# A change to a kernel

A Trainium2 kernel in raw Bass. Each change is traced through the code before it is run; then its result is given, and at the end why.

## The inputs

From the reference program:

~~~python
kernel_name = 'mk_seq_preln_d1_jaxref_r4_6a69b6'
~~~

The reference program's inputs, by name, type and shape:

~~~text
L0_attn_x: float32 [2, 1024, 512]
L0_attn_w_qkv: float32 [512, 1536]
L0_attn_w_out: float32 [512, 512]
L0_attn_decay_param: float32 [16]
L0_ffn_gate_w: float32 [512, 8]
L0_ffn_w_gate: float32 [8, 512, 352]
L0_ffn_w_up: float32 [8, 512, 352]
L0_ffn_w_down: float32 [8, 352, 512]
L0_ffn_sw_gate: float32 [512, 704]
L0_ffn_sw_up: float32 [512, 704]
L0_ffn_sw_down: float32 [704, 512]
~~~

## The kernel

This version passes the check below. Parts that the changes do not touch are left out, as marked.

~~~python
from contextlib import ExitStack
import concourse.bass as bass
from concourse import mybir
P = 128
F32 = mybir.dt.float32
F32R = mybir.dt.float32r
F16 = mybir.dt.float16
BF16 = mybir.dt.bfloat16
I32 = mybir.dt.int32
U32 = mybir.dt.uint32
ALU = mybir.AluOpType
ACT = mybir.ActivationFunctionType
# ... lines 13 to 18 left out
def preln_decay_attention_moe(nc, x, w_qkv, w_out, decay, gate_w, w_gate, w_up, w_down,
                              sw_gate, sw_up, sw_down, out):
    B, S, D = x.shape
    T = B * S
# ... lines 23 to 25 left out
    KC = D // P
    NT = T // P
    BLK = 512
    TPB = BLK // P
    NB = T // BLK
# ... lines 31 to 33 left out
    FC = (F + P - 1) // P
# ... lines 35 to 43 left out
    with ExitStack() as ctx:
        def sb(name, shape, dt=F32, stack=ctx):
            return stack.enter_context(nc.sbuf_tensor(name, shape, dt))
        def psum(name, shape, dt=F32, stack=ctx):
            return stack.enter_context(nc.psum_tensor(name, shape, dt))
# ... lines 49 to 87 left out
        wo_h = asb("wo_h", [P, KC, D], F32R)
        wo_l = asb("wo_l", [P, KC, D], F32R)
# ... lines 90 to 114 left out
        at_l = asb("at_l", [P, 2, KC, BLK], F32R)
        den = asb("den", [P, BLK])
        at_h = asb("at_h", [P, KC, BLK], F32R)
# ... lines 118 to 189 left out
        turn = psum("turn", [P, KC, P], stack=pa)
        RING = 5
        ring = [psum(f"ring{i}", [P, BLK], stack=pa) for i in range(RING)]
        ps_den = psum("ps_den", [P, BLK], stack=pa)
# ... lines 194 to 204 left out
        names = """wk0 wk1 wk2 wk3 wk4 wk5 wk6 wk7 w_in0 w_in1 w_in2 w_hi w_lo consts dec_in dec_e dec_1 dec_ok gw_in
            xl0 xl1 xs0 xs1 stat1 var1 veps1 rstd1 xn1 turned1 hi1 lo1 k_mm v_mm q_mm k_act q_act
            phik_s kv_s sk_s skv_s carry_s phiq_s qk_s num_s den_mm den_max rden_s ex_mm a_s ah_s
            al_s out_mm xr0 xr1 x2_s stat2 var2 veps2 rstd2_s norm2_s hi2_s xn2_s xg0 xg1 gw_sq_s gw_mm gw_set
# ... lines 209 to 214 left out
        blocks = range(NB)
        chunks = range(KC)
# ... lines 217 to 228 left out
        shared_raw = [shared[:, GAP + at:GAP + at + (DN if m // HALVES == 2 else GU)]
                      for m, at in enumerate(shared_at[:-1])] + [last_raw[:, :]]
        shared_done = [shared[:, at:at + raw.shape[1]].bitcast(F16) for at, raw in zip(shared_at, shared_raw)]
        assert shared_at[-1] + GAP == HALVES * EXPERT
        pieces = [(E, m // HALVES, m % HALVES, raw, done) for m, (raw, done) in enumerate(zip(shared_raw, shared_done))]
        SHARED_PIECES = len(pieces)
        pieces += [(e, kind, 0, routed_raw[:, e, at:at + n], routed_done[:, e, 2 * at:2 * (at + n)])
                   for e in range(E) for kind, (at, n) in enumerate(((GATE_AT, GU), (UP_AT, GU), (DOWN_AT, DN)))]
# ... lines 237 to 261 left out
        def turned_x(t):
            return ps_den[:, :].rearrange("p (k q) -> p k q", k=KC) if t < TPB and t % 2 else turn[:, :, :]
        NORM_STEP = 1
        SPLIT_STEP = 9
        assert NT * 2 * E <= 512 and NORM_STEP + SHARED_PIECES < 2 * KC < SPLIT_STEP <= NB * KC - SHARED_PIECES
# ... lines 267 to 270 left out
        release = []
        def bank(eng, freed_by, value):
            m = len(release)
            if m >= RING:
                eng.wait_ge(*release[m - RING])
            release.append((s[freed_by], value))
            return ring[m % RING]
# ... lines 278 to 293 left out
        def _(pe):
            def split_product(ps, pairs):
                steps = []
                for (ah, al), (bh, bl) in pairs:
                    steps += [(ah, bh), (ah, bl), (al, bh)]
                for i, (a, b) in enumerate(steps):
                    ins = pe.matmul(ps, a, b, start=(i == 0), stop=(i == len(steps) - 1))
                return ins
            def column_norms(m):
                w = pieces[m][3]
                pe.wait_ge(s["fold_s"], m + 1)
                if m:
                    pe.wait_ge(s["max_s"], m)
                n = w.shape[1] // 4
                for k in range(2):
                    ins = pe.matmul(norms_of(m), ones_h[:, :], squares[:, k * n:(k + 1) * n],
                                    start=(k == 0), stop=(k == 1))
                ins.then_inc(s["norm_mm"], 1)
            turned = []
            def turn_free():
                if turned:
                    pe.wait_ge(*turned[-1])
            def turn_x1(t):
                pe.wait_ge(s["xn1"], t + 1)
                if t >= TPB:
                    turn_free()
                elif t >= 2:
                    pe.wait_ge(s["lo1"], t - 1)
                turned.append((s["lo1"], t + 1))
                for k in chunks:
                    ins = pe.transpose(turned_x(t)[:, k, :], xn[:, k * P:(k + 1) * P], ident[:, :])
                ins.then_inc(s["turned1"], 1)
            def gate_norms():
                pe.wait_ge(s["over_0"], 1)
                pe.wait_ge(s["gw_sq_s"], 1)
                pe.matmul(ps_gate[:, 0:KC * E], ones_h[:, :], gw_sq[:, :], start=True, stop=True).then_inc(s["gw_mm"], 1)
            def project(n, c, z):
                if n == 0 and c == 0:
                    pe.wait_ge(s["w_lo"], KC * {1: 1, 2: 2, 0: 3}[z])
                i = n * KC + c
                name, freed = {0: ("q", "q_act"), 1: ("k", "k_act"), 2: ("v", "kv_s")}[z]
                items[(n, c, name)] = len(release)
                ps = bank(pe, freed, i + 1)
                pairs = []
                for k in chunks:
                    cols = slice(z * D + c * P, z * D + (c + 1) * P)
                    pairs.append(((wq_h[:, k, cols], wq_l[:, k, cols]), (xnT_h[:, n % 2, k, :], xnT_l[:, n % 2, k, :])))
                split_product(ps[:, :], pairs).then_inc(s[name + "_mm"], 1)
            def sum_heads(n, c):
                i = n * KC + c
                if i == 1:
                    pe.wait_ge(s["consts"], 2)
                pe.wait_ge(s["qk_s"], i + 1)
                if n and c == 1:
                    pe.wait_ge(s["den_max"], n)
# ... lines 349 to 360 stand in the diff
                    pe.wait_ge(s["a_s"], (NB - 1) * KC + c + 1)
                return ps
            def expand(n):
                pe.wait_ge(s["rden_s"], n + 1)
                for c in chunks:
                    if n < NB - 1:
                        items[(n, c, "ex")] = len(release)
                        ps = bank(pe, "a_s", n * KC + c + 1)
                    else:
                        ps = last_bank(c, "a_s", 0)
                    rows = slice(DH * c, DH * (c + 1))
# ... lines 372 to 378 stand in the diff
                    items[(n, j, "out")] = len(release)
                    ps = bank(pe, "x2_s", n * TPB + j + 1)
# ... lines 381 to 388 stand in the diff
                    pe.wait_ge(s["max_s"], SHARED_PIECES)
                pe.wait_ge(*tile_sem("xg", t))
                xg = xg_even if t % 2 == 0 else xg_odd
                at = 2 * E * t
                for k in chunks:
                    pe.matmul(ps_gate[:, at:at + 2 * E], xg[:, k, :], gw_hl[:, k, :], start=(k == 0), stop=False)
                for k in chunks:
                    ins = pe.matmul(ps_gate[:, at:at + E], xg[:, KC + k, :], gw_hl[:, k, 0:E], start=False,
                                    stop=(k == KC - 1))
                ins.then_inc(s["gate_mm"], 1)
            x_halves = lambda b: [xT[:, b, h * KC:(h + 1) * KC] for h in range(2)]
            def product(ps, a, w, n, start, stop):
                steps = [(i, j, k) for k in range(n) for i, j in ((0, 0), (0, 1), (1, 0))]
                for q, (i, j, k) in enumerate(steps):
                    ins = pe.matmul(ps, a[i][:, k, :], w(j, k), start=(start and q == 0),
                                    stop=(stop and q == len(steps) - 1))
                return ins
            def gate_product(u, t, tb, w, first=False):
                pe.wait_ge(s[f"xin{tb}"], 8 * (t - tb) + 16)
                if not first:
                    pe.wait_ge(s["silu_s"], u)
                product(ps_g[:, 0:F], x_halves(tb), w, KC, True, True).then_inc(s["g_mm"], 1)
            def up_product(u, tb, w, first=False):
                if not first:
                    pe.wait_ge(s["hid_s"], u)
                product(ps_u[:, 0:F], x_halves(tb), w, KC, True, True).then_inc(s["u_mm"], 1)
            def turn_hidden(u, first=False):
                pe.wait_ge(s["hid_s"], u + 1)
                if not first:
                    pe.wait_ge(s["hidT_s"], u)
                for c, col in enumerate(FCOL):
                    ins = pe.transpose(turn_h[:, c, :], hid[:, col:col + P], ident[:, :])
                ins.then_inc(s["turned_h"], 1)
            def down_product(u, t, w, start, stop, first=False):
                pe.wait_ge(s["hidT_s"], u + 1)
                if start and not first:
                    pe.wait_ge(s["y_s"], t)
                ins = product(ps_y[:, :], [hidT[:, h] for h in range(2)], w, FC, start, stop)
                if stop:
                    ins.then_inc(s["y_mm"], 1)
            halfword = lambda w, j, n, at, m: w[:, j * n + at:j * n + at + m]
            def shared_gu(kind, half):
                def chunk(j, k):
                    at = (k % 2) * HALVES * F + half * F
                    return halfword(shared_done[HALVES * kind + k // 2], j, GU, at, F)
                return chunk
            def shared_unit(half):
                return shared_gu(0, half), shared_gu(1, half)
            def shared_down(half):
                return lambda j, c: halfword(shared_done[HALVES * 2 + half], j, DN, c * D, D)
            def routed_unit(r):
# ... lines 440 to 457 left out
            for n in blocks:
                def before(step, *args):
                    if n:
                        step(n - 1, *args)
                def logits_of(j):
                    if n >= 2:
                        gate((n - 2) * TPB + j)
                def norm_step(i):
                    if 0 <= i - 1 - NORM_STEP < SHARED_PIECES:
                        column_norms(i - 1 - NORM_STEP)
                def next_x(j):
                    if n + 1 < NB:
                        turn_x1((n + 1) * TPB + j)
                pe.wait_ge(s["lo1"], (n + 1) * TPB)
                project(n, 0, K)
                before(sum_heads, KC - 1)
                project(n, 0, V)
                norm_step(n * KC)
                project(n, 0, Q)
                project(n, 1, K)
                if n == 0:
                    gate_norms()
                logits_of(0)
                project(n, 1, V)
                norm_step(n * KC + 1)
                before(expand)
                project(n, 1, Q)
                logits_of(1)
                project(n, 2, K)
                next_x(0)
                project(n, 2, V)
                logits_of(2)
                sum_heads(n, 1)
                norm_step(n * KC + 2)
                next_x(1)
                project(n, 2, Q)
                next_x(2)
                logits_of(3)
                before(output, 0)
                project(n, 3, K)
                next_x(3)
                before(output, 1)
                project(n, 3, V)
                norm_step(n * KC + 3)
                before(output, 2)
                project(n, 3, Q)
                before(output, 3)
            ring_use = lambda b: max(m for m in range(len(release)) if m % RING == b)
            before_last = (NB - 2) * TPB
            last = (NB - 1) * TPB
            sum_heads(NB - 1, KC - 1)
            pe.wait_ge(s["split_s"], SHARED_PIECES)
            pe.wait_ge(*release[ring_use(0)])
            gate_w, up_w = shared_unit(0)
            gate_product(0, 0, 0, gate_w, True)
# ... lines 513 to 532 stand in the diff
                t, half = u // 2, u % 2
                t_next = (u + 1) // 2
                if u + 1 < HALVES * NT:
                    gate_w, up_w = shared_unit(1 - half)
                else:
                    pe.wait_ge(s["split_s"], len(pieces) - 1)
                    pe.wait_ge(s["tables_s"], 1)
                    gate_w, up_w = routed_unit(0)
                gate_product(u + 1, t_next, t_next % 2, gate_w)
                turn_hidden(u)
                up_product(u + 1, t_next % 2, up_w)
                if u == 1:
                    gate(last + 1)
                if u == 2:
                    gate(last + 2)
                    gate(last + 3)
                if norm_unit(u - 1) is not None:
                    column_norms(norm_unit(u - 1))
                if u == RANK_UNIT:
                    rank_tokens()
                for m in table_choices(u - 1):
                    table_product(m, start=m == 0, stop=m == TOPK * NT - 1)
                down_product(u, t, shared_down(half), half == 0, half == 1, t == 0)
            def job_step(r, b, ahead=2):
                u = HALVES * NT + r
                if ahead >= 1:
                    gate_w, up_w = routed_unit(r + 1)
                    gate_product(u + 1, NT + r + 1, 1 - b, gate_w)
                turn_hidden(u)
                if ahead >= 1:
                    up_product(u + 1, 1 - b, up_w)
                e = pe.value_load(job_e[0:1, bass.ds(r, 1)], min_val=0, max_val=E - 1)
                down_product(u, NT + r, lambda j, c: routed_done[:, e, down_at(j, c):down_at(j, c) + D], True, True)
            pe.wait_ge(s["split_s"], len(pieces))
            with pe.Fori(0, (JOBS - 3) // 2) as i:
                job_step(2 * i, 0)
                job_step(2 * i + 1, 1)
            job_step(JOBS - 3, 0)
            job_step(JOBS - 2, 1, ahead=1)
            job_step(JOBS - 1, 0, ahead=0)
        @block.sync
        def _(sp):
            def load_x(t):
                if t >= TPB:
                    sp.wait_ge(s["xn1"], t - 1)
                sp.dma_start(x_rows(t), xf[t * P:(t + 1) * P, :]).then_inc(x_loaded(t)[0], 16)
            def load_res(t):
                if t >= 2:
                    sp.wait_ge(s["x2_s"], t - 1)
                else:
                    sp.wait_ge(s["xn1"], TPB)
                sp.dma_start(x_res[:, t % 2, :], xf[t * P:(t + 1) * P, :]).then_inc(s[f"xr{t % 2}"], 16)
            def store_tile(t):
                sp.wait_ge(s["x2_s"], t + 1)
# ... lines 587 to 637 left out
            for n in range(NB + 2):
                for j in (0, 1):
                    if n and n + 1 < NB:
# ... lines 641 to 645 left out
                if n + 1 < NB:
# ... lines 647 to 649 left out
                if n + 1 < NB:
                    load_x((n + 1) * TPB + 3)
                if n == NB - 1:
                    turn_tile(0)
                    turn_tile(1)
                for j in (0, 1):
                    if 1 <= n <= NB:
                        store_tile((n - 1) * TPB + j)
                        turn_rows((n - 1) * TPB + j)
                if n == NB:
# ... lines 660 to 673 left out
        def _(pool):
            step = [0]
            def const(ins):
                step[0] += 1
                ins.then_inc(s["cst_a"], 1)
# ... lines 679 to 687 left out
            def rstd_of(mv, ve, rs, gate, value, got, done, by=1.0):
                pool.wait_ge(s[gate], value)
# ... lines 690 to 714 left out
            for n in range(NB + 2):
# ... lines 716 to 718 left out
                if n + 1 < NB:
                    for t in range(TPB):
                        rstd_1((n + 1) * TPB + t)
                for t in (0, 1):
                    if 1 <= n <= NB:
# ... lines 724 to 768 left out
            for t in range(NT - AHEAD + 1):
                for u in (2 * t, 2 * t + 1):
                    if norm_unit(u) is not None:
# ... lines 772 to 777 left out
            for r in range(AHEAD):
                gather(r)
                if r == 0:
                    for u in range(2 * (NT - AHEAD + 1), HALVES * NT):
                        if norm_unit(u) is not None:
# ... lines 783 to 790 left out
        def _(act):
# ... lines 792 to 797 left out
            def hi_w(m):
                act.wait_ge(*raw_in(m))
                act.copy(part_of(m, wq_h, wo_h), raw(m)).then_inc(s["w_hi"], 1)
            def phi_parts(n, c, which):
                i = n * KC + c
                item = k_item if which == 0 else q_item
                act.wait_ge(s["k_mm" if which == 0 else "q_mm"], i + 1)
                if i:
                    act.wait_ge(s["phik_s" if which == 0 else "num_s"], i)
                z = ring[item(n, c) % RING]
                act.activation(exp_z[:, which, :], z[:, :], ACT.Exp)
                act.activation(relu_z[:, which, :], z[:, :], ACT.Relu)\
                    .then_inc(s["k_act" if which == 0 else "q_act"], 1)
            def hi_a(n, c):
                i = n * KC + c
                act.wait_ge(s["a_s"], i + 1)
                if n:
                    act.wait_ge(s["out_mm"], n * TPB)
                act.copy(at_h[:, c, :], num[:, n % 2, c, :]).then_inc(s["ah_s"], 1)
            def hi_2(t):
                act.wait_ge(s["norm2_s"], t + 1)
                if t >= 2:
                    act.wait_ge(s[f"xn2_out{t % 2}"], 16 * (t // 2))
                    act.wait_ge(s[f"xg{t % 2}"], 16 * (t // 2))
                act.copy(xn2_hl[:, t % 2, 0:D], xn2[:, :]).then_inc(s["hi2_s"], 1)
            def square(m):
# ... lines 824 to 827 left out
                elif x < E and kind == 0:
                    act.wait_ge(s[f"w{x}"], 16 * 4)
                elif x == 0 and kind == 2:
# ... lines 831 to 855 left out
            def gate_silu(u, by, first=False):
                act.wait_ge(s["g_mm"], u + 1)
                if not first:
                    act.wait_ge(s["hid_s"], u)
                act.activation(silu[:, :], ps_g[:, 0:F], ACT.Silu, scale=by).then_inc(s["silu_s"], 1)
            def upper_hidT(u, first=False):
                act.wait_ge(s["turned_h"], u + 1)
                act.copy(hidT[:, 0], turn_h[:, 0:FC, :]).then_inc(s["hidTh_s"], 1)
            def move_y(t, b, first=False):
                act.wait_ge(s["y_mm"], t + 1)
                if not first:
                    act.wait_ge(s[f"yo{b}"], 8 * (t - b))
                act.activation(y_job[:, b, :], ps_y[:, :], ACT.Copy, scale=y_scale[:, E:E + 1])\
                    .then_inc(s["y_s"], 1)
            def piece_step(i):
                if i < KC:
                    hi_w(QKV_PARTS + i)
                if 0 <= i - NORM_STEP < SHARED_PIECES:
                    square(i - NORM_STEP)
                if 0 <= i - SPLIT_STEP < SHARED_PIECES:
                    upper(i - SPLIT_STEP)
            for n in blocks:
                def rows_before(j, ago):
                    if n >= ago:
                        hi_2((n - ago) * TPB + j)
                phi_parts(n, 0, 0)
                rows_before(1, 2)
                phi_parts(n, 0, 1)
                rows_before(2, 2)
                piece_step(n * KC)
                phi_parts(n, 1, 0)
                rows_before(3, 2)
                if n:
                    for c in chunks:
                        hi_a(n - 1, c)
                phi_parts(n, 1, 1)
                piece_step(n * KC + 1)
                if n == 0:
                    hi_gate()
                phi_parts(n, 2, 0)
                def next_x(j):
                    if n + 1 < NB:
                        hi_x((n + 1) * TPB + j)
                next_x(0)
                next_x(1)
                phi_parts(n, 2, 1)
                next_x(2)
                piece_step(n * KC + 2)
                phi_parts(n, 3, 0)
                next_x(3)
                rows_before(0, 1)
                phi_parts(n, 3, 1)
                piece_step(n * KC + 3)
# ... lines 909 to 923 stand in the diff
            upper_hidT(1)
            hi_2(last + 3)
            move_y(0, 0, first=True)
            for u in range(2, HALVES * NT):
                t, half = u // 2, u % 2
                if u + 1 < HALVES * NT:
                    gate_silu(u + 1, shared_by)
                else:
                    act.wait_ge(s["tables_s"], 2)
                    gate_silu(u + 1, job_silu[:, 0:1])
                upper_hidT(u)
                for e in range(1, E):
                    if u == max(3 * (e - 1), 4):
                        act.wait_ge(s["over_0"], 2)
                        load_expert(act, e)
                for m in split_pieces(u):
                    upper(m)
                if norm_unit(u) is not None:
                    square(norm_unit(u))
                if u == 3:
                    act.wait_ge(s["rt_exp_in"], 1)
                    act.activation(tab_a[:, :, :], tab_a[:, :, :], ACT.Exp).then_inc(s["rt_exp"], 1)
                if half == 1:
                    move_y(t, t % 2, first=t < 2)
            def job_step(r, b, ahead=2):
                u = HALVES * NT + r
                if ahead >= 1:
                    gate_silu(u + 1, job_silu[:, bass.ds(r + 1, 1)])
                upper_hidT(u)
            with act.Fori(0, (JOBS - 3) // 2) as i:
                job_step(2 * i, 0)
                job_step(2 * i + 1, 1)
            job_step(JOBS - 3, 0)
            job_step(JOBS - 2, 1, ahead=1)
            job_step(JOBS - 1, 0, ahead=0)
        @block.vector
        def _(dve):
            loc = [0]
            def link(ins):
                loc[0] += 1
                ins.then_inc(s["d_route"], 1)
                dve.wait_ge(s["d_route"], loc[0])
            def stats_x(t):
                b = t % 2
                dve.wait_ge(*x_loaded(t))
                if t >= 2:
                    dve.wait_ge(s["xn1"], t - 1)
                dve.bn_stats(stats[:, b, :], x_rows(t)).then_inc(s["stat1"], 1)
                dve.wait_ge(s["stat1"], t + 1)
                dve.bn_aggr(mean_var[:, b, :], stats[:, b, :]).then_inc(s["var1"], 1)
            def norm_x(t):
# ... lines 975 to 984 left out
                dve.wait_ge(s["hi1"], t + 1)
                dve.tensor_tensor(xnT_l[at], turned_x(t), xnT_h[at].bitcast(F32), ALU.subtract)\
                    .then_inc(s["lo1"], 1)
            def lo_w(m):
                dve.wait_ge(s["w_hi"], m + 1)
                dve.tensor_tensor(part_of(m, wq_l, wo_l), raw(m), part_of(m, wq_h, wo_h).bitcast(F32), ALU.subtract)\
                    .then_inc(s["w_lo"], 1)
            def states(n, c):
                i = n * KC + c
                dcol = dec[:, c:c + 1].broadcast_to([P, BLK])
                if i:
                    for name in ("kv_s", "sk_s", "skv_s", "qk_s", "num_s"):
                        dve.wait_ge(s[name], i)
                    dve.wait_ge(s["carry_s"], 2 * i)
                dve.wait_ge(s["k_act"], i + 1)
                dve.scalar_tensor_tensor(out=run_k[:, :], in0=exp_z[:, 0, :], scalar=1.0, in1=relu_z[:, 0, :],
                                         op0=ALU.min, op1=ALU.add).then_inc(s["phik_s"], 1)
                dve.wait_ge(s["phik_s"], i + 1)
                dve.wait_ge(s["v_mm"], i + 1)
                dve.tensor_tensor(run_kv[:, :], run_k[:, :], ring[v_item(n, c) % RING][:, :], ALU.mult)\
                    .then_inc(s["kv_s"], 1)
                start = n % BPS == 0
                if not start:
                    dve.wait_ge(s["carry_s"], 2 * (i - KC + 1))
                dve.tensor_tensor_scan(run_k[:, :], dcol, run_k[:, :], 0.0 if start else carry[:, 0, c:c + 1],
                                       ALU.mult, ALU.add).then_inc(s["sk_s"], 1)
                dve.wait_ge(s["kv_s"], i + 1)
                dve.tensor_tensor_scan(run_kv[:, :], dcol, run_kv[:, :], 0.0 if start else carry[:, 1, c:c + 1],
                                       ALU.mult, ALU.add).then_inc(s["skv_s"], 1)
            def query(n, c):
                i = n * KC + c
                dve.wait_ge(s["q_act"], i + 1)
                phi_q = relu_z[:, 1, :]
                dve.scalar_tensor_tensor(out=phi_q, in0=exp_z[:, 1, :], scalar=1.0, in1=phi_q,
                                         op0=ALU.min, op1=ALU.add).then_inc(s["phiq_s"], 1)
                dve.wait_ge(s["sk_s"], i + 1)
                dve.tensor_copy(carry[:, 0, c:c + 1], run_k[:, BLK - 1:BLK]).then_inc(s["carry_s"], 1)
                dve.wait_ge(s["phiq_s"], i + 1)
                if i >= 2:
                    dve.wait_ge(s["den_mm"], i - 1)
                dve.tensor_tensor(qk[:, c % 2, :], phi_q, run_k[:, :], ALU.mult).then_inc(s["qk_s"], 1)
                dve.wait_ge(s["skv_s"], i + 1)
                dve.tensor_copy(carry[:, 1, c:c + 1], run_kv[:, BLK - 1:BLK]).then_inc(s["carry_s"], 1)
                if n >= 2:
                    dve.wait_ge(s["out_mm"], (n - 1) * TPB)
                dve.tensor_tensor(num[:, n % 2, c, :], phi_q, run_kv[:, :], ALU.mult).then_inc(s["num_s"], 1)
            def denominators(n):
                dve.wait_ge(s["den_mm"], (n + 1) * KC)
                if n:
                    dve.wait_ge(s["ex_mm"], n * KC)
                dve.tensor_scalar(den[:, :], ps_den[:, :], DEN_EPS, None, ALU.max).then_inc(s["den_max"], 1)
# ... lines 1036 to 1057 stand in the diff
                if t >= 2:
                    dve.wait_ge(s[f"x2_out{b}"], 16 * (t // 2))
                    dve.wait_ge(s["norm2_s"], t - 1)
# ... lines 1061 to 1066 stand in the diff
                dve.bn_aggr(mean_var2[:, b, :], stats2[:, b, :]).then_inc(s["var2"], 1)
            def norm_2(t):
                b = t % 2
                dve.wait_ge(s["var2"], t + 1)
                dve.wait_ge(s["rstd2_s"], t + 1)
                if t:
                    dve.wait_ge(s["xn2_s"], t)
                dve.tensor_scalar(xn2[:, :], x2[:, b, :], mean_var2[:, b, 0:1], rstd2[:, b:b + 1],
                                  ALU.subtract, ALU.mult).then_inc(s["norm2_s"], 1)
            def lo_2(t):
                dve.wait_ge(s["hi2_s"], t + 1)
                hl = xn2_hl[:, t % 2, :]
                dve.tensor_tensor(hl[:, D:2 * D], xn2[:, :], hl[:, 0:D], ALU.subtract).then_inc(s["xn2_s"], 1)
            def rest_hidT(u):
                dve.wait_ge(s["hidTh_s"], u + 1)
                dve.tensor_tensor(hidT[:, 1], turn_h[:, 0:FC, :], hidT[:, 0], ALU.subtract).then_inc(s["hidT_s"], 1)
            def hidden(u, by, first=False):
                dve.wait_ge(s["silu_s"], u + 1)
                dve.wait_ge(s["u_mm"], u + 1)
                if not first:
                    dve.wait_ge(s["turned_h"], u)
                dve.scalar_tensor_tensor(out=hid[:, :], in0=ps_u[:, 0:F], scalar=by, in1=silu[:, :],
                                         op0=ALU.mult, op1=ALU.mult).then_inc(s["hid_s"], 1)
            setn = [0]
            def set_link(ins):
                setn[0] += 1
                ins.then_inc(s["d_set"], 1)
                dve.wait_ge(s["d_set"], setn[0])
            def fold(m):
                half = pieces[m][3].shape[1] // 2
                dve.wait_ge(s["square_s"], m + 1)
                dve.tensor_tensor(squares[:, 0:half], squares[:, 0:half], squares[:, half:2 * half], ALU.add)\
                    .then_inc(s["fold_s"], 1)
            def column_max(m):
                x, kind, h, w, done = pieces[m]
                to = part_max[:, kind, h:h + 1] if x == E else col_max[:, x, kind:kind + 1]
                dve.wait_ge(s["norm_mm"], m + 1)
                dve.tensor_reduce(to, norms_of(m), AX_X, ALU.max).then_inc(s["max_s"], 1)
            def set_scales(x, n):
                dve.wait_ge(s["max_s"], SHARED_PIECES + 3 * (n - 1))
                big, he, sc, un = col_max[:, x, :], half_exp[:, x, :], scale[:, x, :], unscale[:, x, :]
                bits = lambda ap: ap.bitcast(I32)
                if x == E:
                    set_link(dve.tensor_tensor(big, part_max[:, :, 0], part_max[:, :, 1], ALU.add))
                set_link(dve.tensor_scalar(big, big, 2.0 ** -120, None, ALU.max))
                set_link(dve.tensor_scalar(he, bits(big), 24, None, ALU.arith_shift_right))
                set_link(dve.tensor_scalar(bits(un), he, 50, None, ALU.add))
                set_link(dve.tensor_scalar(bits(un), bits(un), 1 << 23, None, ALU.mult))
                set_link(dve.tensor_scalar(bits(sc), bits(un), -1, (127 + 127) << 23, ALU.mult, ALU.add))
                dve.tensor_scalar(silu_scale[:, x:x + 1], un[:, 0:1], 1.0 / LN_SCALE, None, ALU.mult)
                dve.tensor_scalar(hid_scale[:, x:x + 1], sc[:, 0:1], HID_SCALE / LN_SCALE, None, ALU.mult)
# ... lines 1118 to 1154 left out
            def gate_scale():
                bits = lambda ap: ap.bitcast(I32)
                steps = [0]
                def gw_link(ins):
                    steps[0] += 1
                    ins.then_inc(s["gw_set"], 1)
# ... lines 1161 to 1172 left out
            for n in blocks:
# ... lines 1174 to 1176 left out
                def tile_before(step, j, ago=1):
                    if n >= ago:
                        step((n - ago) * TPB + j)
                def next_x(step, j):
                    if n + 1 < NB:
# ... lines 1182 to 1186 left out
                    if 0 <= m < SHARED_PIECES:
                        column_max(m)
                    if 0 <= m + 1 < SHARED_PIECES:
                        fold(m + 1)
                    if m == SHARED_PIECES - 1:
                        set_scales(E, 1)
                def split_step(i):
                    if 0 <= i - SPLIT_STEP < SHARED_PIECES:
                        split(i - SPLIT_STEP)
                before(denominators)
                states(n, 0)
                tile_before(lo_2, 1, 2)
                tile_before(norm_2, 2, 2)
                tile_before(residual, 3, 2)
                query(n, 0)
                tile_before(lo_2, 2, 2)
                max_step(n * KC)
                next_x(stats_x, 0)
                next_x(stats_x, 1)
                tile_before(norm_2, 3, 2)
                states(n, 1)
                if n == 0:
                    gate_scale()
                next_x(norm_x, 0)
                tile_before(lo_2, 3, 2)
                before(divide)
                split_step(n * KC)
                query(n, 1)
                max_step(n * KC + 1)
                before(lo_a)
                next_x(lo_x, 0)
                next_x(norm_x, 1)
                next_x(stats_x, 2)
                states(n, 2)
                next_x(lo_x, 1)
                next_x(norm_x, 2)
                next_x(stats_x, 3)
                next_x(lo_x, 2)
                next_x(norm_x, 3)
                split_step(n * KC + 1)
                query(n, 2)
                if n == 0:
                    lo_gate()
                max_step(n * KC + 2)
                next_x(lo_x, 3)
                tile_before(residual, 0)
                states(n, 3)
                tile_before(norm_2, 0)
                tile_before(residual, 1)
                split_step(n * KC + 2)
                tile_before(lo_2, 0)
# ... lines 1238 to 1264 stand in the diff
            residual(t + 7)
            lo_2(t + 6)
            norm_2(t + 7)
            rest_hidT(1)
            lo_2(t + 7)
            hidden(2, shared_by)
            wide = lambda ap: ap.unsqueeze(2).broadcast_to([P, NT, E])
            def softmax_in():
                dve.wait_ge(s["gate_mm"], NT)
                both = ps_gate[:, 0:NT * 2 * E].rearrange("p (t e) -> p t e", e=2 * E)
                dve.tensor_scalar(logits[:, :, :], both[:, :, E:2 * E], logit_un[:, 0:1], None, ALU.mult)\
                    .then_inc(s["logit_s"], 1)
                stores_done(dve)
                dve.wait_ge(s["logit_s"], 1)
                link(dve.scalar_tensor_tensor(out=logits[:, :, :], in0=both[:, :, 0:E], scalar=logit_un[:, 0:1],
                                              in1=logits[:, :, :], op0=ALU.mult, op1=ALU.add))
                link(dve.tensor_reduce(row_a[:, :], logits[:, :, :], AX_X, ALU.max))
                dve.tensor_tensor(tab_a[:, :, :], logits[:, :, :], wide(row_a[:, :]), ALU.subtract)\
                    .then_inc(s["rt_exp_in"], 1)
            def softmax_out():
                dve.wait_ge(s["rt_exp"], 1)
                link(dve.tensor_reduce(row_a[:, :], tab_a[:, :, :], AX_X, ALU.add))
                link(dve.reciprocal(row_b[:, :], row_a[:, :]))
                link(dve.tensor_tensor(score[:, :, :], tab_a[:, :, :], wide(row_b[:, :]), ALU.mult))
            def best_two():
                for t in range(NT):
                    ins = dve.max(top[:, t, :], score[:, t, :])
                link(ins)
            def best_experts():
                for t in range(NT):
                    ins = dve.max_index(top_i[:, t, :], top[:, t, :], score[:, t, :])
                link(ins)
            def picks():
                dve.wait_ge(s["cst_b"], 1)
                link(dve.tensor_scalar(choice_w[:, :, :], top[:, :, 0:TOPK].rearrange("p t k -> p k t"), PICK_SCALE,
                                       None, ALU.mult))
                dve.tensor_copy(entry[:, :, 0], token_1[:, :, :].rearrange("p k t -> p (k t)"))
                weights = choice_w[:, :, :].rearrange("p k t -> p (k t)")
                link(dve.tensor_copy(entry[:, :, 1], weights))
                dve.tensor_tensor(entry[:, :, 2], weights, entry[:, :, 1], ALU.subtract)
                link(dve.tensor_copy(top_f[:, :, :], top_i[:, :, 0:TOPK].rearrange("p t k -> p k t")))
                over_t = iota_e[:, :].unsqueeze(1).broadcast_to([P, NT, E])
                for k in range(TOPK):
                    ins = dve.tensor_tensor(pick[:, k], wide(top_f[:, k, :]), over_t, ALU.is_equal)
                link(ins)
                dve.tensor_tensor(picked[:, :, :], pick[:, 0], pick[:, 1], ALU.add).then_inc(s["picked_s"], 1)
            def first_slots():
                dve.wait_ge(s["route_mm"], 2)
                totals = ps_rank[:, P:2 * P].rearrange("p (t e) -> p e t", e=E)
                link(dve.tensor_copy(count[:, :, :], totals))
                flat = lambda ap: ap.rearrange("p e t -> p (e t)")
# ... lines 1316 to 1389 left out
            for u in range(2, HALVES * NT):
                rest_hidT(u)
                if u + 1 < HALVES * NT:
                    hidden(u + 1, shared_by)
                else:
                    hidden(u + 1, job_hid[:, 0:1])
                if 2 * FIRST_TABLE <= u <= 2 * LAST_TABLE and u % 2 == 0:
                    one_hots(u // 2 - FIRST_TABLE)
                if norm_unit(u - 1) is not None:
# ... lines 1399 to 1406 left out
            def job_step(r, b, ahead=2):
                rest_hidT(HALVES * NT + r)
                if ahead >= 1:
                    hidden(HALVES * NT + r + 1, job_hid[:, bass.ds(r + 1, 1)])
# ... lines 1411 to 1419 left out
def kernel(**inputs):
# ... lines 1421 to 1430 left out
    B, S, D = inputs['L0_attn_x'].shape
# ... lines 1432 to 1435 left out
~~~

## The check

Each version is built for the chip and then run in the instruction-level simulator with its race detector on. The run must end, and the outputs must be finite and agree with the reference within bounds. A version can fail by a data race, a semaphore race, a deadlock, NaN or inf, wrong values, a read of memory that it has not written, or a refusal by the build. The simulator fills memory that was never written with NaN and refuses most reads of bytes that still belong to an earlier tile. The race detector takes semaphore waits and drains, with what follows from them, as order. Queue order serves between TensorE's matmuls and transposes, except in the row-tile case below; on another engine it does not order a compute instruction's write after an earlier compute instruction's read, whatever the distance. It also counts as data races, when nothing orders them, two engines on one PSUM bank and 32-partition quadrant, reads included; two matmuls from different row tiles of one tiling mode into one bank and quadrant; and two Pool instructions in which different Q7 cores both read or both write the same 16 partitions, the cores being counted from each operand's start partition. A wait on an engine's compute instruction covers its earlier compute instructions. Most reads of SBUF or PSUM bytes last written under another tensor's name are refused, padding included.

## Change 1, to the kernel above

~~~diff
--- before.py
+++ after.py
@@ -349,12 +349,14 @@
                 for cc in (c - 1, c):
                     pe.matmul(ps_den[DH * cc:DH * (cc + 1), :], head_of[:, :], qk[:, cc % 2, :],
                               start=True, stop=True, tile_position=(0, DH * cc)).then_inc(s["den_mm"], 1)
-            last_banks = [(turn[:, :, :].rearrange("p k q -> p (k q)"), None), (ring[1], 1), (ring[2], 2), (ring[4], 4)]
+            last_banks = [(turn[:, :, :].rearrange("p k q -> p (k q)"), None), (ps_den, None), (ring[2], 2), (ring[4], 4)]
             def last_bank(c, freed_by, value):
                 ps, m = last_banks[c]
                 if freed_by == "a_s":
-                    if m is None:
+                    if c == 0:
                         turn_free()
+                    elif c == 1:
+                        pe.wait_ge(s["den_max"], NB)
                     else:
                         pe.wait_ge(*release[ring_use(m)])
                 else:
@@ -372,7 +374,8 @@
                     pe.matmul(ps[:, :], of_head[rows, c, :], den[rows, :], start=True, stop=True,
                               tile_position=(DH * c, 0)).then_inc(s["ex_mm"], 1)
             def output(n, j):
-                pe.wait_ge(s["al_s"], (n + 1) * KC)
+                if n < NB - 1 or j:
+                    pe.wait_ge(s["al_s"], (n + 1) * KC)
                 if n == 0 and j == 0:
                     pe.wait_ge(s["w_lo"], PARTS)
                 if n < NB - 1:
@@ -381,8 +384,13 @@
                 else:
                     ps = last_bank(j, "x2_s", 0)
                 tok = slice(j * P, (j + 1) * P)
-                split_product(ps[:, :], [((at_h[:, k, tok], at_l[:, n % 2, k, tok]), (wo_h[:, k, :], wo_l[:, k, :]))
-                                         for k in chunks]).then_inc(s["out_mm"], 1)
+                for k in chunks:
+                    if n == NB - 1 and j == 0:
+                        pe.wait_ge(s["al_s"], n * KC + k + 1)
+                    for i, (a, w) in enumerate(((at_h[:, k, tok], wo_h[:, k, :]), (at_h[:, k, tok], wo_l[:, k, :]),
+                                                (at_l[:, n % 2, k, tok], wo_h[:, k, :]))):
+                        ins = pe.matmul(ps[:, :], a, w, start=(k == 0 and i == 0), stop=(k == KC - 1 and i == 2))
+                ins.then_inc(s["out_mm"], 1)
             def gate(t):
                 if t == 0:
                     pe.wait_ge(s["gw_l_s"], 1)
@@ -513,20 +521,20 @@
             pe.wait_ge(*release[ring_use(3)])
             up_product(0, 0, up_w, True)
             gate(before_last)
-            gate(before_last + 1)
             expand(NB - 1)
             gate_w, up_w = shared_unit(1)
             gate_product(1, 0, 0, gate_w)
             up_product(1, 0, up_w)
+            output(NB - 1, 0)
+            gate(before_last + 1)
+            output(NB - 1, 1)
+            output(NB - 1, 2)
             gate(before_last + 2)
-            output(NB - 1, 0)
-            output(NB - 1, 1)
-            gate(before_last + 3)
-            output(NB - 1, 2)
             pe.wait_ge(s["x2_s"], last + 1)
             turn_hidden(0, True)
             output(NB - 1, 3)
-            pe.wait_ge(s["x2_s"], last + 2)
+            gate(before_last + 3)
+            pe.wait_ge(*release[ring_use(1)])
             down_product(0, 0, shared_down(0), True, False, True)
             gate(last)
             for u in range(1, HALVES * NT):
@@ -909,15 +917,15 @@
             shared_by = silu_scale[:, E:E + 1]
             before_last = (NB - 2) * TPB
             last = (NB - 1) * TPB
+            gate_silu(0, shared_by, True)
             hi_2(before_last + 1)
-            gate_silu(0, shared_by, True)
-            hi_2(before_last + 2)
             for c in chunks:
                 hi_a(NB - 1, c)
+            gate_silu(1, shared_by)
+            hi_2(before_last + 2)
             hi_2(before_last + 3)
-            gate_silu(1, shared_by)
+            upper_hidT(0)
             hi_2(last)
-            upper_hidT(0)
             hi_2(last + 1)
             gate_silu(2, shared_by)
             hi_2(last + 2)
@@ -1036,22 +1044,25 @@
                 dve.wait_ge(s["den_max"], n + 1)
                 dve.reciprocal(den[:, :], den[:, :]).then_inc(s["rden_s"], 1)
             def last_bank(c):
-                return (turn[:, :, :].rearrange("p k q -> p (k q)"), ring[1][:, :], ring[2][:, :], ring[4][:, :])[c]
-            def divide(n):
-                for c in chunks:
+                return (turn[:, :, :].rearrange("p k q -> p (k q)"), ps_den[:, :], ring[2][:, :], ring[4][:, :])[c]
+            def divide(n, which=chunks):
+                for c in which:
                     i = n * KC + c
                     dve.wait_ge(s["ex_mm"], i + 1)
                     dve.wait_ge(s["num_s"], i + 1)
                     a = num[:, n % 2, c, :]
                     dve.tensor_tensor(a, a, last_bank(c) if n == NB - 1 else ring[items[(n, c, "ex")] % RING][:, :], ALU.mult).then_inc(s["a_s"], 1)
-            def lo_a(n):
-                for c in chunks:
+            def lo_a(n, which=chunks):
+                for c in which:
                     i = n * KC + c
                     dve.wait_ge(s["ah_s"], i + 1)
                     a = num[:, n % 2, c, :]
                     dve.tensor_tensor(at_l[:, n % 2, c, :], a, at_h[:, c, :].bitcast(F32), ALU.subtract)\
                         .then_inc(s["al_s"], 1)
             def residual(t):
+                sum_2(t)
+                stats_2(t)
+            def sum_2(t):
                 b = t % 2
                 dve.wait_ge(s["out_mm"], t + 1)
                 dve.wait_ge(*tile_sem("xr", t))
@@ -1061,6 +1072,8 @@
                 n, j = t // TPB, t % TPB
                 dve.tensor_tensor(x2[:, b, :], last_bank(j) if n == NB - 1 else ring[items[(n, j, "out")] % RING][:, :], x_res[:, b, :], ALU.add)\
                     .then_inc(s["x2_s"], 1)
+            def stats_2(t):
+                b = t % 2
                 dve.wait_ge(s["x2_s"], t + 1)
                 dve.bn_stats(stats2[:, b, :], x2[:, b, :]).then_inc(s["stat2"], 1)
                 dve.wait_ge(s["stat2"], t + 1)
@@ -1238,27 +1251,36 @@
                 query(n, 3)
                 max_step(n * KC + 3)
                 split_step(n * KC + 3)
-                tile_before(norm_2, 1)
-                tile_before(residual, 2)
+                if n < NB - 1:
+                    tile_before(norm_2, 1)
+                    tile_before(residual, 2)
             t = (NB - 2) * TPB
             shared_by = hid_scale[:, E:E + 1]
+            sum_2(t + 2)
             denominators(NB - 1)
+            norm_2(t + 1)
+            hidden(0, shared_by, True)
+            divide(NB - 1, (0, 1))
+            lo_a(NB - 1, (0,))
+            divide(NB - 1, (2,))
+            lo_a(NB - 1, (1,))
+            divide(NB - 1, (3,))
+            lo_a(NB - 1, (2, 3))
             lo_2(t + 1)
-            hidden(0, shared_by, True)
+            stats_2(t + 2)
+            sum_2(t + 3)
             norm_2(t + 2)
-            residual(t + 3)
-            divide(NB - 1)
+            hidden(1, shared_by)
+            stats_2(t + 3)
             lo_2(t + 2)
+            residual(t + 4)
             norm_2(t + 3)
-            lo_a(NB - 1)
+            residual(t + 5)
             lo_2(t + 3)
-            residual(t + 4)
             norm_2(t + 4)
-            residual(t + 5)
+            residual(t + 6)
             lo_2(t + 4)
             norm_2(t + 5)
-            hidden(1, shared_by)
-            residual(t + 6)
             rest_hidT(0)
             lo_2(t + 5)
             norm_2(t + 6)
~~~

### Trace

1. The hunks in order.
- PE `last_banks`: entry 1 goes from `ring[1]` to `ps_den`. The wait for c == 1 becomes `den_max >= NB`, and c == 0 keeps `turn_free()`.
- PE `output`: tile 0 of the last block waits on `al_s` per chunk. The matmul loop is written out with the same three products.
- PE tail: `gate`, `output` and the product calls are reordered. The wait `x2_s >= last + 2` is replaced by `release[ring_use(1)]`.
- ACT tail: `gate_silu(0)` and `gate_silu(1)` move earlier, and `upper_hidT(0)` moves before `hi_2(last)`.
- DVE: `last_bank` is changed to match. `divide` and `lo_a` take a chunk list, and `residual` splits into `sum_2` and `stats_2`.
- DVE tail: in the last block, norm_2 1 and residual 2 leave the loop. The tail is reordered, and `hidden(1)` moves up.

2. Ring indices. Block 0 takes 12 banks (K, V, Q for 4 chunks) and each later block takes 20. The total is 12 + 20(NB-1), which is 2 modulo 5. The last items, backwards, are out3 (ring 1), Q3 (0), out2 (4), V3 (3), out1 (2), K3 (1) and out0 (0). Writing bl for `before_last`, ring_use(2) waits x2_s >= bl+2, ring_use(4) waits x2_s >= bl+3, and ring_use(1) waits x2_s >= bl+4 = last.

3. Does the new `expand(NB-1)` have free banks?
- c = 0 uses `turn` after `turn_free()`.
- c = 1 uses `ps_den`. Its last reader is the `tensor_scalar` in `denominators`, which increments `den_max` to NB, and PE waits for NB.
- c = 3 needs x2_s >= bl+3. DVE provides it with `sum_2(t + 2)` at the head of the tail, before the divides.
The four row tiles go to four different banks, so there is no row-tile conflict. All are closed.

4. `output(NB-1, 1)` into `ps_den`: `last_bank` waits `a_s >= (NB-1)*KC + 2`, the divide that read the bank. DVE reads it back through the same `last_bank(1)`. The first matmul has start=True at k == 0 and i == 0, so the bits are cleared once per group and the sum is the same as before.

5. `output(NB-1, 0)` by chunk: chunk k waits `al_s >= n*KC + k + 1`. `lo_a` runs in the order 0, 1, 2, 3, and `al_s` k+1 comes after `ah_s` k+1 (DVE waited on it), so `at_h` and `at_l` are both written. For j >= 1 the full wait remains.

6. Removed wait `x2_s >= last + 2` before `down_product(0)`: it covered DVE's read of ring[1] in the residual, after the old output 1 wrote it. Ring[1] now ends with out3 of block NB-2, whose reader is `sum_2(t + 3)`, giving x2_s = last. The bank that `ps_y` occupies is defined in lines left out; the old wait suggests ring[1]. The PE wait x2_s >= last + 1 placed earlier already covers that value.

7. `sum_2`/`stats_2` split. `sum_2(t+2)` writes x2[:, 0] and waits norm2_s >= t+1, met by norm_2(bl) in the loop. `norm_2(t+1)` reads x2[:, 1], its statistics come from the loop, and it waits xn2_s >= t+1, met by lo_2(bl). `sum_2(t+3)` waits norm2_s >= t+2, met by that norm. `stats_2(t+2)` precedes `norm_2(t+2)`. No overwrite is found.

8. ACT against DVE. `gate_silu(0)` needs g_mm 1. `hi_2(bl+1)` needs norm_2(bl+1), which follows `denominators`. `hi_a` needs the divides. `gate_silu(1)` needs hid_s >= 1 from `hidden(0)` and g_mm 2 from PE after `expand`. `lo_2(t+1)` follows `hi_2(bl+1)`. Everything up to here can proceed.

9. Can the moved `hidden(1, shared_by)` start? `first` is False, so it executes `dve.wait_ge(s["turned_h"], u)` with u = 1. The only printed increment is in `turn_hidden`: `ins.then_inc(s["turned_h"], 1)`. So PE must have run `turn_hidden(0, True)`.

10. PE before `turn_hidden(0, True)`: output 0, `gate(before_last + 1)`, output 1, output 2, `gate(before_last + 2)`, then `pe.wait_ge(s["x2_s"], last + 1)`. `x2_s` rises once per `sum_2`, in tile order. DVE before `hidden(1)` has run sums through `sum_2(t + 3)`, where t + 3 = last - 1, so x2_s = last. The value last + 1 comes from `residual(t + 4)`, which stands after `hidden(1)`, `stats_2(t + 3)` and `lo_2(t + 2)` on the same DVE stream. The DVE wait holds that stream.

11. Could an offset be miscounted? `t = (NB - 2) * TPB` with TPB = 4 gives t + 4 = (NB-1)*TPB = `last`. Before the change, `hidden(1)` came after `residual(t + 5)`, so x2_s was already last + 2 and PE could turn hid first. Now DVE waits for turned_h >= 1 while PE waits for x2_s >= last + 1: a closed cycle.

12. A second cycle lies in the same stretch. `gate(before_last + 2)` waits for the `xg` load of tile bl+2, which needs its rows normalised and split by `lo_2(t + 2)`. That call also follows `hidden(1)` on DVE, while the gate precedes `turn_hidden(0)` on PE. The exact load waits are partly left out, but step 10 is enough on its own.

13. ACT does not break the cycle. After `gate_silu(1)` it runs `hi_2(bl+2)`, for which norm_2(t+2) has been issued, then `hi_2(bl+3)`, which needs a norm behind `hidden(1)`. ACT increments neither `turned_h` nor `x2_s`.

14. Weighing: the banks, the statistics split and the per-chunk waits all close, and no race is found ahead of this point. The cycle between `turned_h >= 1` on DVE and `x2_s >= last + 1` on PE does not depend on timing. The forecast is that the run stops in a deadlock at the tail.

Verdict before the run: it deadlocks (chance of passing: 2 in 100).

### Result

The version deadlocked.

~~~text
DeadlockException: Deadlock detected!
simulate(): machine quiescent with 35 timeline(s) still parked — deadlock:
  core 0 I-1225: parked on SemWait { wait: SyncWait { sync_type: semaphore, id: 162, ant_name: Some("xg0"), wait_mode: sem_ge_imm, wait_value: Some(96), wait_reg: None }, receive_overhead_ns: 29 }
  core 0 I-3937: parked on SemWait { wait: SyncWait { sync_type: semaphore, id: 161, ant_name: Some("xn2_s"), wait_mode: sem_ge_imm, wait_value: Some(11), wait_reg: None }, receive_overhead_ns: 0 }
  core 0 I-4199: parked on SemWait { wait: SyncWait { sync_type: semaphore, id: 156, ant_name: Some("var2"), wait_mode: sem_ge_imm, wait_value: Some(12), wait_reg: None }, receive_overhead_ns: 35 }
[cut]
~~~

## Why change 1 failed

Another version passed the same check. Against the failing version:

~~~diff
--- before.py
+++ after.py
@@ -1270,7 +1270,6 @@
             stats_2(t + 2)
             sum_2(t + 3)
             norm_2(t + 2)
-            hidden(1, shared_by)
             stats_2(t + 3)
             lo_2(t + 2)
             residual(t + 4)
@@ -1280,6 +1279,7 @@
             norm_2(t + 4)
             residual(t + 6)
             lo_2(t + 4)
+            hidden(1, shared_by)
             norm_2(t + 5)
             rest_hidT(0)
             lo_2(t + 5)
~~~

The fault is `hidden(1, shared_by)` placed after `norm_2(t + 2)` on DVE. Not being first, it runs `dve.wait_ge(s["turned_h"], u)` with u = 1, and PE's first increment of that semaphore is in `turn_hidden(0, True)`. Before that call PE must pass `gate(before_last + 2)`. The gate waits for a tile written only after `lo_2(t + 2)`, which stands behind `hidden(1)` on DVE.

The message's numbers fit NB = 4, `before_last` = 8: `xg0` >= 96 = 16·6 is tile 10, `xn2_s` >= 11 is tile 10's split, and `var2` >= 12 is tile 11's `stats_2(t + 3)`. The DVE wait itself is not in the shown part; the printed code gives it, and the passing version differs only in the place of that call. Past the gate, PE would still need `x2_s` >= `last + 1`, raised by `residual(t + 4)`, also behind `hidden(1)`.

The repair issues `hidden(1)` after `lo_2(t + 4)`, behind both, and so cures the cycle. In the first kernel it stood after `norm_2(t + 5)`, behind the same calls. The rule is in the code: each stream holds at a `wait_ge` until its increment comes. A chip would hang too (not run); the Trainium skill's page on debugging hangs names unsatisfiable semaphore waits as a cause.

The trace in hindsight. Steps 9 and 10 decided it: `hidden(1)` needs `turned_h` >= 1 while what PE needs stands behind it. Step 11 is false in "PE waits for x2_s >= last + 1": PE parks earlier, at the gate's `xg0` >= 96 for tile 10. Step 14 repeats this by naming that pair as the cycle; step 12, called "A second cycle", is the one met first. Both hang on the same misplaced line, and the passing version has neither. Step 12 leaned on left-out load lines; the message's `xg0` and `xn2_s` waits bear it out. Step 6 guessed the bank of `ps_y`, which the deadlock does not settle. The recounts of steps 2 and 7 hold.

To carry over. When a call is moved earlier in one engine's stream, find the instruction that raises each semaphore it waits on, list every wait that precedes that instruction on its own engine, and check that none of their producers now stands behind the moved call.
